# Start-up of the attention pipeline: split wmod load and modulation rows, moved gate, bias-bound and token-scale steps

A Trainium2 kernel in raw Bass, reviewed for correctness before it was run.

## The reference

~~~python
import numpy as np
import jax
import jax.numpy as jnp
def _softmax(x, axis=-1):
    return jax.nn.softmax(x, axis=axis)
def _gelu(x):
    return jax.nn.gelu(x, approximate=True)
def _silu(x):
    return jax.nn.silu(x)
def _sigmoid(x):
    return jax.nn.sigmoid(x)
def _layernorm(x, axis=-1, eps=1e-05):
    m = jnp.mean(x, axis=axis, keepdims=True)
    v = jnp.var(x, axis=axis, keepdims=True)
    return (x - m) / jnp.sqrt(v + eps)
def _scatter_add(tgt, idx, src, axis=0):
    return tgt.at[idx].add(src)
def _segment_sum(src, seg, n):
    return jax.ops.segment_sum(src, seg, n)
kernel_name = 'mk_adaln_d1_jaxref_r4_20a058'
def setup_inputs(seed: int=0):
    np.random.seed(seed)
    _w = jnp.asarray
    def _L0_attn_setup():
        import jax, jax.numpy as jnp
        import numpy as np
        EPS = 1e-06
        key = jax.random.key(seed)
        ks = jax.random.split(key, 8)
        B, S, D = (4, 512, 256)
        sc = 1.0 / np.sqrt(D)
        return {'x_seq': jax.random.normal(ks[0], (B, S, D), jnp.float32), 'Wq': jax.random.normal(ks[1], (D, D), jnp.float32) * sc, 'bq': jax.random.normal(ks[2], (D,), jnp.float32) * 0.01, 'Wk': jax.random.normal(ks[3], (D, D), jnp.float32) * sc, 'bk': jax.random.normal(ks[4], (D,), jnp.float32) * 0.01, 'Wv': jax.random.normal(ks[5], (D, D), jnp.float32) * sc, 'bv': jax.random.normal(ks[6], (D,), jnp.float32) * 0.01, 'gamma': jnp.float32(0.9)}
    _L0_attn_in = _L0_attn_setup()
    def _L0_ffn_setup():
        import jax, jax.numpy as jnp
        import numpy as np
        D_MODEL, D_FF, N_EXP = (256, 1024, 8)
        key = jax.random.key(seed)
        ks = jax.random.split(key, 8)
        s = lambda fan_in: 1.0 / np.sqrt(fan_in)
        x = jax.random.normal(ks[0], (4, 512, D_MODEL), dtype=jnp.float32)
        Wr = jax.random.uniform(ks[1], (N_EXP, D_MODEL), jnp.float32, -s(D_MODEL), s(D_MODEL))
        br = jax.random.uniform(ks[2], (N_EXP,), jnp.float32, -s(D_MODEL), s(D_MODEL))
        W1 = jax.random.uniform(ks[3], (N_EXP, D_FF, D_MODEL), jnp.float32, -s(D_MODEL), s(D_MODEL))
        b1 = jax.random.uniform(ks[4], (N_EXP, D_FF), jnp.float32, -s(D_MODEL), s(D_MODEL))
        W2 = jax.random.uniform(ks[5], (N_EXP, D_MODEL, D_FF), jnp.float32, -s(D_FF), s(D_FF))
        b2 = jax.random.uniform(ks[6], (N_EXP, D_MODEL), jnp.float32, -s(D_FF), s(D_FF))
        return {'x': x, 'Wr': Wr, 'br': br, 'W1': W1, 'b1': b1, 'W2': W2, 'b2': b2}
    _L0_ffn_in = _L0_ffn_setup()
    _L0_c = _w((lambda *s: np.random.randn(*s).astype(np.float32) * 0.05)(2, 256))
    _L0_wmod = _w((lambda *s: np.random.randn(*s).astype(np.float32) * 0.05)(256, 6 * 256) * 256 ** (-0.5))
    _d = {'L0_attn_x_seq': _L0_attn_in['x_seq'], 'L0_attn_Wq': _L0_attn_in['Wq'], 'L0_attn_bq': _L0_attn_in['bq'], 'L0_attn_Wk': _L0_attn_in['Wk'], 'L0_attn_bk': _L0_attn_in['bk'], 'L0_attn_Wv': _L0_attn_in['Wv'], 'L0_attn_bv': _L0_attn_in['bv'], 'L0_attn_gamma': _L0_attn_in['gamma'], 'L0_ffn_Wr': _L0_ffn_in['Wr'], 'L0_ffn_br': _L0_ffn_in['br'], 'L0_ffn_W1': _L0_ffn_in['W1'], 'L0_ffn_b1': _L0_ffn_in['b1'], 'L0_ffn_W2': _L0_ffn_in['W2'], 'L0_ffn_b2': _L0_ffn_in['b2'], 'L0_c': _L0_c, 'L0_wmod': _L0_wmod}
    _x0 = _d['L0_attn_x_seq']
    _d['L0_attn_x_seq'] = jax.random.normal(jax.random.fold_in(jax.random.key(seed), 1), (2, 2048, 256), dtype=_x0.dtype)
    del _x0
    return _d
def reference(L0_attn_x_seq, L0_attn_Wq, L0_attn_bq, L0_attn_Wk, L0_attn_bk, L0_attn_Wv, L0_attn_bv, L0_attn_gamma, L0_ffn_Wr, L0_ffn_br, L0_ffn_W1, L0_ffn_b1, L0_ffn_W2, L0_ffn_b2, L0_c, L0_wmod):
    def _L0_attn_ref(x_seq, Wq, bq, Wk, bk, Wv, bv, gamma):
        import jax, jax.numpy as jnp
        import numpy as np
        EPS = 1e-06
        B, S, D = x_seq.shape
        q = jax.nn.relu(jnp.einsum('bsd,ed->bse', x_seq, Wq) + bq)
        k = jax.nn.relu(jnp.einsum('bsd,ed->bse', x_seq, Wk) + bk)
        v = jnp.einsum('bsd,ed->bse', x_seq, Wv) + bv
        def step(carry, qkv):
            s, z = carry
            q_t, k_t, v_t = qkv
            s = gamma * s + jnp.einsum('bi,bj->bij', k_t, v_t)
            z = gamma * z + k_t
            num = jnp.einsum('bi,bij->bj', q_t, s)
            denom = jnp.sum(q_t * z, axis=-1, keepdims=True) + EPS
            return ((s, z), num / denom)
        s0 = jnp.zeros((B, D, D), x_seq.dtype)
        z0 = jnp.zeros((B, D), x_seq.dtype)
        qkv = (jnp.swapaxes(q, 0, 1), jnp.swapaxes(k, 0, 1), jnp.swapaxes(v, 0, 1))
        _, ys = jax.lax.scan(step, (s0, z0), qkv)
        return jnp.swapaxes(ys, 0, 1)
    def _L0_ffn_ref(x, Wr, br, W1, b1, W2, b2):
        import jax, jax.numpy as jnp
        import numpy as np
        D_MODEL, D_FF, N_EXP = (256, 1024, 8)
        B, S, D = x.shape
        xf = x.reshape(-1, D)
        logits = xf @ Wr.T + br
        expert_idx = jnp.argmax(logits, axis=-1)
        h = jax.nn.relu(jnp.einsum('td,efd->etf', xf, W1) + b1[:, None, :])
        y = jnp.einsum('etf,edf->etd', h, W2) + b2[:, None, :]
        out = y[expert_idx, jnp.arange(xf.shape[0])]
        return out.reshape(B, S, D)
    x = L0_attn_x_seq
    mod = (_silu(L0_c) @ L0_wmod).reshape(L0_c.shape[0], 6, 1, -1)
    sa, ca, ga, sb, cb, gb = (mod[:, 0], mod[:, 1], mod[:, 2], mod[:, 3], mod[:, 4], mod[:, 5])
    ga = (2 * (ga >= 0) - 1) * jnp.maximum(jnp.abs(ga), 0.25)
    gb = (2 * (gb >= 0) - 1) * jnp.maximum(jnp.abs(gb), 0.25)
    h = _layernorm(x, axis=-1) * (1 + ca) + sa
    x = x + ga * _L0_attn_ref(h, L0_attn_Wq, L0_attn_bq, L0_attn_Wk, L0_attn_bk, L0_attn_Wv, L0_attn_bv, L0_attn_gamma)
    h = _layernorm(x, axis=-1) * (1 + cb) + sb
    x = x + gb * _L0_ffn_ref(h, L0_ffn_Wr, L0_ffn_br, L0_ffn_W1, L0_ffn_b1, L0_ffn_W2, L0_ffn_b2)
    return x
_drawn_inputs = setup_inputs
def setup_inputs(seed=0):
    import zlib
    import numpy as np
    out = dict(_drawn_inputs(seed))
    spreads = {}
    factors = {'L0_attn_Wq': 5.674,
     'L0_attn_bq': 8.0,
     'L0_attn_Wk': 4.985,
     'L0_attn_bk': 8.0,
     'L0_attn_bv': 8.0,
     'L0_ffn_br': 3.467,
     'L0_ffn_b1': 8.0,
     'L0_ffn_b2': 8.0}
    for name, (base, spread) in spreads.items():
        noise = np.random.default_rng([zlib.crc32(name.encode()), seed]).standard_normal(out[name].shape)
        drawn = base * np.exp(spread * noise) if base else spread * noise
        out[name] = jnp.asarray(drawn.astype(out[name].dtype))
    for name, factor in factors.items():
        out[name] = (out[name] * factor).astype(out[name].dtype)
    return out
~~~

## The kernel before

This version passed the check below.

Parts that the change does not touch are left out, as marked.

~~~python
from contextlib import ExitStack
import numpy as np
import concourse.bass as bass
from concourse import mybir
F32 = mybir.dt.float32
F16 = mybir.dt.float16
I32 = mybir.dt.int32
ALU = mybir.AluOpType
ACT = mybir.ActivationFunctionType
AX_X, AX_XY = mybir.AxisListType.X, mybir.AxisListType.XY
P = 128
B, S, D = 2, 2048, 256
DK = D // P
NE, F = 8, 1024
FK = F // P
NTOK = B * S
NCH = NTOK // P
NT = NCH + NE - 1
DZ = D + 1
LN_EPS, DEN_EPS = 1e-5, 1e-6
INIT = B * (DK + 1) + 3
LOAD, STATS, NORM, XPOSE, PROJ, SCORE, ATTEND, NORM2, XPOSE2, LOGIT = -6, -3, -2, -1, 0, 1, 2, 3, 4, 5
COLS = {}
# ... lines 24 to 28 left out
NCONST = _at
NM = 2 * NE
MW = DK * F
TOP = 14
EXPONENT = 0x7F800000
EXP_ONE = 1 << 23
HID_SCALE = 2.0 ** -23
def constants():
# ... lines 37 to 51 left out
    return c
def need(eng, sem, count):
    if isinstance(count, int) and count <= 0:
        return
    eng.wait_ge(sem, count)
def slots(eng, unroll, first, loop, last, slot):
    for k in range(first, loop[0]):
# ... lines 59 to 74 left out
ATT = (B, -3, (4, 13), 18)
ATT_S = (B, -3, (4, 4), 18)
FFN = (4, -1, (2, 9), 9)
MAX, HI, LO = 0, 1, 2
PIECES, STAGES = 4, 4
def build(nc, x, wqkv, bqk, bvb, gamma, wr, brb, w_raw, b1, b2b, c_t, wmod, consts, out):
    rows = nc.dram_tensor("token_rows", [NTOK, 2 * D], F32, kind="Internal").ap()
    mods = nc.dram_tensor("mod_rows", [1, B * 4 * D], F32, kind="Internal").ap()
    with ExitStack() as ctx:
        def sb(name, shape, dt=F32):
            return ctx.enter_context(nc.sbuf_tensor(name, shape, dt))
        def sem(name):
            return ctx.enter_context(nc.semaphore(name))
        bank = {n: ctx.enter_context(nc.psum_tensor(f"ps_{n}", [P, 512], F32))
# ... lines 89 to 160 left out
        spare = w[:, 10:13].rearrange("p m i c -> p (m i c)").bitcast(F32)
        wmod_sb = spare[:, 0:DK * 6 * D].rearrange("p (k m) -> p k m", k=DK)
        _o = DK * 6 * D
        c_sb = spare[:, _o:_o + 4].rearrange("p (k b) -> p k b", k=DK)
        c_exp = spare[:, _o + 4:_o + 8].rearrange("p (k b) -> p k b", k=DK)
        c_silu = spare[:, _o + 8:_o + 12].rearrange("p (k b) -> p k b", k=DK)
        sign_sb = spare[0:B, _o + 16:_o + 16 + D]
        mag_sb = spare[0:B, _o + 16 + D:_o + 16 + 2 * D]
        raw_sb = spare[0:B, _o + 16 + 2 * D:_o + 16 + 3 * D]
        mod2_sb = spare[0:B, _o + 16 + 3 * D:_o + 16 + 7 * D]
        raw_w = w[:].rearrange("p m i c -> p m (i c)").bitcast(F32)
        gamma_sb, fixed = small[:, 0:1], small[:, 8:11]
        x_scale, x_unscale = small[:, 12:13], small[:, 13:14]
        b1_max, b1_all = small[:, 16:16 + NE], small[:, 24:24 + NE]
        piece_max, w_most, all_max = small[:, 52:52 + PIECES], small[:, 34:35], small[:, 35:36]
        bits, x_most = small[:, 36:37], small[:, 40:44]
        hid_unit, y_unit = small[:, 44:45], small[:, 45:46]
        c16 = sb("c16", [P, 3 * P + NT], F16)
        before16, ones16 = c16[:, 0:P], c16[:, P:2 * P]
        slot_no16, tile_no16 = c16[:, 2 * P:3 * P], c16[:, 3 * P:3 * P + NT]
        def con(name):
            a, b = COLS[name]
            return cst[:, a:b]
        ident = con("ident")
        s_const, s_x = sem("constants_landed"), [sem(f"x_landed_{b}") for b in range(B)]
        s_cmod, s_gamma, s_wqkv, s_misc = (sem("c_wmod_landed"), sem("gamma_landed"), sem("wqkv_landed"),
                                           sem("biases_landed"))
        s_wraw, s_c = sem("w_raw_landed"), sem("c_landed")
        (s_wmaxh, s_wboth, s_wmax, s_wbits, s_wscale, s_whi, s_wlo) = map(sem, (
            "w_max_halves", "w_max_lane", "w_max_all", "w_scale_step", "w_scale_ready", "w_hi_ready", "w_lo_ready"))
        s_ready = sem("tile_constants_all_ready")
        s_w1 = sem("w1_half_copied")
        s_gpart, s_gate = sem("gate_part_ready"), sem("gate_ready")
        s_modd, s_modl, s_bound, s_bmax, s_xstep, s_xscale, s_c16, s_hhi, s_hlo, s_thi, s_tlo = map(sem, (
            "mod_rows_in_dram", "mod_rows_landed", "b1_max_lane", "b1_max_all", "x_scale_step", "x_scale_ready",
            "consts16_ready", "hid_hi_ready", "hid_lo_ready", "tok_hi_ready", "tok_lo_ready"))
        s_cexp, s_csilu, s_modt, s_modt_ready = (sem("c_exp_ready"), sem("c_silu_ready"), sem("mod_t_done"),
                                                 sem("mod_t_ready"))
        s_modb, s_modb_ready, s_setup = sem("mod_rows_done"), sem("mod_rows_ready"), sem("setup_step")
        s_pow = sem("power_step")
        s_marks = sem("marks")
        s_decay, s_init = sem("decay_ready"), sem("state_cleared")
        (s_st1, s_mv1, s_rs1s, s_rs1, s_xn1, s_xt, s_ht) = map(sem, (
            "stats1", "mean_var1", "rstd1_step", "rstd1", "xn1_ready", "x_transposed", "h_t_ready"))
        (s_qkp, s_vp, s_q, s_k, s_qg, s_v) = map(sem, (
            "qk_projected", "v_projected", "q_ready", "k_ready", "qg_ready", "v_ready"))
        (s_kx, s_kg, s_sc, s_att) = map(sem, ("k_transposed", "kg_ready", "scores_done", "att_ready"))
        (s_o, s_kv, s_state, s_den, s_rden, s_atn, s_x1) = map(sem, (
            "attended_done", "kv_done", "state_ready", "den_ready", "rden_ready", "attended_ready", "x1_ready"))
        (s_st2, s_mv2, s_rs2s, s_rs2, s_xn2, s_h2s, s_h2) = map(sem, (
            "stats2", "mean_var2", "rstd2_step", "rstd2", "xn2_ready", "h2_step", "h2_ready"))
        (s_h2x, s_h2t, s_lg, s_lgr) = map(sem, ("h2_transposed", "h2_t_ready", "logits_done", "logits_ready"))
        s_sx = [sem(f"x1_stored_{b}") for b in range(B)]
        s_sh = [sem(f"h2_stored_{b}") for b in range(B)]
# ... lines 215 to 245 left out
        def part_piece(m, part, i):
            return piece(w[:, bass.ds(m, 1), part, :].rearrange("p a c -> p (a c)"), i)
        def load_matrix(eng, m):
            alone(eng, (s_wraw, 16 * m), (s_wlo, m - STAGES + 1))
            eng.dma_start(raw_w[:, bass.ds(landing(m), 1), :].rearrange("p a c -> p (a c)"),
                          w_raw[bass.ds(m, 1)].rearrange("a p c -> p (a c)")).then_inc(s_wraw, 16)
        def token_row(g, r):
            return r * S + g * P
        @block.sync
        def _(sp):
            sp.dma_start(c_sb, c_t).then_inc(s_c, 16)
            def slot(k, u):
                if it := att_item(k, u, LOAD):
                    n, g, r = it
                    alone(sp, (s_x[r], g * 16), (s_x1, n - 7))
                    sp.dma_start(x_sb[:, r, bass.ds(g % 4, 1), :].rearrange("p a d -> p (a d)"),
                                 x[bass.ds(token_row(g, r), P), :]).then_inc(s_x[r], 16)
                    if isinstance(n, int) and n == 0:
                        sp.dma_start(cst[:], consts).then_inc(s_const, 16)
                    if isinstance(n, int) and n == 1:
                        sp.dma_start(wqkv_sb[:], wqkv).then_inc(s_wqkv, 16)
                        sp.dma_start(bqk_sb[:], bqk).then_inc(s_wqkv, 16)
                        sp.dma_start(bv_sb[:], bvb).then_inc(s_misc, 16)
                        sp.dma_start(wr_sb[:], wr).then_inc(s_misc, 16)
                        sp.dma_start(br_sb[:], brb).then_inc(s_misc, 16)
                        sp.dma_start(b1_sb[:], b1).then_inc(s_misc, 16)
                        sp.dma_start(b2_sb[:], b2b).then_inc(s_misc, 16)
                if u == 1 and isinstance(k, int) and -2 <= k < STAGES - 2:
                    load_matrix(sp, k + 2)
                if u == 0 and (not isinstance(k, int) or STAGES - 1 <= k < NM - 1):
                    load_matrix(sp, k + 1)
                if it := att_item(k, u, ATTEND):
                    n, g, r = it
                    alone(sp, (s_sx[r], g * 16), (s_x1, n + 1))
                    sp.dma_start(rows[bass.ds(token_row(g, r), P), 0:D], x1_sb[:, r, :]).then_inc(s_sx[r], 16)
                if isinstance(k, int) and (k, u) == (0, 0):
                    sp.wait_ge(s_modb_ready, 1)
                    sp.dma_start(mods.rearrange("a (b m) -> (a b) m", b=B), mod2_sb).then_inc(s_modd, 16)
                    sp.wait_ge(s_modd, 16)
                    sp.dma_start(mod_rows_sb[:].rearrange("p b m d -> p (b m d)"),
                                 mods.to_broadcast([P, B * 4 * D])).then_inc(s_modl, 16)
                if it := att_item(k, u, NORM2):
                    n, g, r = it
                    alone(sp, (s_sh[r], g * 16), (s_h2, n + 1))
                    sp.dma_start(rows[bass.ds(token_row(g, r), P), D:2 * D], h2[:, r, :]).then_inc(s_sh[r], 16)
            slots(sp, *ATT, slot)
        @block.gpsimd
        def _(pool):
# ... lines 294 to 297 left out
            def inverse_deviation(n, r, s_mv, mv, rs, s_step, s_free, s_ready):
                pool.wait_ge(s_mv, n + 1)
                need(pool, s_free, n - 1)
                pool.tensor_tensor(rs[:, r, 0:1], mv[:, r, 1:2], fixed[:, 1:2], ALU.add).then_inc(s_step, 1)
                pool.wait_ge(s_step, 3 * n + 1)
                pool.tensor_tensor(rs[:, r, 1:2], rs[:, r, 0:1], fixed[:, 0:1], ALU.pow).then_inc(s_step, 1)
                pool.wait_ge(s_step, 3 * n + 2)
                pool.tensor_tensor(rs[:, r, 3:4], mv[:, r, 0:1], rs[:, r, 1:2], ALU.mult).then_inc(s_step, 1)
                pool.wait_ge(s_step, 3 * n + 3)
                pool.tensor_tensor(rs[:, r, 2:3], rs[:, r, 3:4], fixed[:, 2:3], ALU.mult).then_inc(s_ready, 1)
            for i, value in enumerate((-0.5, LN_EPS, -1.0)):
                pool.memset(fixed[:, i:i + 1], value).then_inc(s_init, 1)
            pool.wait_ge(s_init, INIT)
            def slot(k, u):
                if isinstance(k, int) and (k, u) == (-1, 1):
                    pool.wait_ge(s_bound, 1)
                    pool.partition_all_reduce(b1_all, b1_max, P, bass.bass_isa.ReduceOp.max).then_inc(s_bmax, 1)
                if it := att_item(k, u, NORM):
                    n, g, r = it
                    inverse_deviation(n, r, s_mv1, mv1, rs1, s_rs1s, s_xn1, s_rs1)
                if it := att_item(k, u, NORM2):
                    n, g, r = it
                    inverse_deviation(n, r, s_mv2, mv2, rs2, s_rs2s, s_xn2, s_rs2)
                    if isinstance(n, int) and n == 0:
                        pool.wait_ge(s_modl, 16)
                    pool.wait_ge(s_xn2, n + 1)
                    need(pool, s_h2x, n - 1)
                    need(pool, s_sh[r], 16 * g)
                    pool.tensor_tensor(xn2[:, r, :], xn2[:, r, :], scale_b[:, r, :], ALU.mult).then_inc(s_h2s, 1)
                    pool.wait_ge(s_h2s, n + 1)
                    pool.tensor_tensor(h2[:, r, :], xn2[:, r, :], shift_b[:, r, :], ALU.add).then_inc(s_h2, 1)
                if u == 0 and (m := matrix_at(k, MAX + 1)) is not None:
                    alone(pool, (s_wboth, m + 1))
                    pool.partition_all_reduce(all_max, w_most, P, bass.bass_isa.ReduceOp.max).then_inc(s_wmax, 1)
                if it := att_item(k, u, PROJ):
                    n, g, r = it
                    if isinstance(n, int) and n == 0:
                        pool.wait_ge(s_decay, 1)
                    pool.wait_ge(s_q, n + 1)
                    need(pool, s_o, n - 1)
                    pool.tensor_tensor(qg_t[:, r], q_t[:, r],
                                       power[:].unsqueeze(1).to_broadcast([P, DK, P]),
                                       ALU.mult).then_inc(s_qg, 1)
            slots(pool, *ATT, slot)
            for b in range(B):
                pool.wait_ge(s_sx[b], 16 * (NCH // B))
                pool.wait_ge(s_sh[b], 16 * (NCH // B))
            pool.wait_ge(s_x1, NCH)
            pool.memset(tok, 0.0).then_inc(s_idx, 1)
            pool.wait_ge(s_idx, 1)
            pool.wait_ge(s_routed, 1)
            def slot(k, u):
                if it := ffn_item(k, u, -1):
# ... lines 351 to 353 left out
                    pool.tensor_tensor(gate_now[:, r, :], gate_part[:, r % 2, 0, :], gate_part[:, r % 2, 1, :],
                                       ALU.add).then_inc(s_gate, 1)
                if it := ffn_item(k, u, 1):
                    n, g, r = it
# ... lines 358 to 361 left out
                    pool.tensor_tensor(done_rows[:, r % 2, :], done_rows[:, r % 2, :], tok[:, r, 0:D],
                                       ALU.add).then_inc(s_done, 1)
                    alone(pool, (s_preps, n + 1), (s_done, n + 1))
                    pool.indirect_dma_start(out, bass.IndirectOffsetOnAxis(idx_out[:, r % 2:r % 2 + 1], 0),
                                            done_rows[:, r % 2, :], None, bounds_check=NTOK - 1,
                                            oob_is_err=False).then_inc(s_out[r % 2], 16)
                if it := ffn_item(k, u, -3):
# ... lines 369 to 377 left out
                    pool.tensor_tensor(b1_now[:, r, :], b1_of.rearrange("p a f -> p (a f)"),
                                       w_scale[:, bass.ds(m, 1)].to_broadcast([P, FK]), ALU.mult).then_inc(s_prep, 1)
                    pool.tensor_tensor(scale_now[:, r, 0:1], w_unscale[:, bass.ds(m, 1)],
                                       w_unscale[:, bass.ds(m + 1, 1)], ALU.mult).then_inc(s_prep, 1)
                    pool.wait_ge(s_prep, 2 * n + 2)
                    pool.tensor_tensor(b1_now[:, r, :], b1_now[:, r, :], hid_unit.to_broadcast([P, FK]), ALU.mult)
                    pool.tensor_tensor(scale_now[:, r, 1:2], scale_now[:, r, 0:1], y_unit,
                                       ALU.mult).then_inc(s_ready, 1)
            slots(pool, *FFN, slot)
            for r in range(2):
                pool.wait_ge(s_out[r], 16 * ((NT + 1 - r) // 2))
        @block.scalar
        def _(act):
            act.dma_start(gamma_sb, gamma).then_inc(s_gamma, 16)
            act.dma_start(wmod_sb, wmod).then_inc(s_cmod, 16)
            act.wait_ge(s_c, 16)
            act.activation(c_exp, c_sb, ACT.Exp, scale=-1.0).then_inc(s_cexp, 1)
            def hi_piece(k, u, j):
                if (m := matrix_at(k, HI + 1 - u)) is not None:
                    i = 2 * (1 - u) + j
                    if i == 0:
                        act.wait_ge(s_wscale, m + 1)
                        if isinstance(m, int) and m > NM - STAGES:
                            act.wait_ge(s_wlo, m)
                    act.activation(part_piece(m, 0, i), raw_piece(m, i), ACT.Copy,
                                   scale=w_scale[:, bass.ds(m, 1)]).then_inc(s_whi, 1)
            def slot(k, u):
                if it := att_item(k, u, SCORE):
# ... lines 406 to 408 left out
                    act.activation(kg[:, r, :], bank["k"][:, 0:D], ACT.Copy,
                                   scale=decay[:, P - 1:P]).then_inc(s_kg, 1)
                if it := att_item(k, u, NORM2):
                    n, g, r = it
# ... lines 413 to 492 left out
        def _(dve):
            steps = [0]
            def step(ins):
                steps[0] += 1
                ins.then_inc(s_setup, 1)
                dve.wait_ge(s_setup, steps[0])
            dve.wait_ge(s_cexp, 1)
            step(dve.tensor_scalar(c_exp, c_exp, 1.0, None, ALU.add))
            step(dve.reciprocal(c_exp, c_exp))
            step(dve.tensor_tensor(c_silu, c_sb, c_exp, ALU.mult))
            dve.memset(small[:, 50:51], 0.0).then_inc(s_csilu, 1)
            dve.wait_ge(s_const, 16)
            dve.wait_ge(s_gamma, 16)
            step(dve.tensor_tensor_scan(decay[:], gamma_sb.to_broadcast([P, P]), con("ident"), 0.0, ALU.mult, ALU.add))
            dve.tensor_tensor_scan(power[:], gamma_sb.to_broadcast([P, P]), con("ones"), 1.0,
                                   ALU.mult, ALU.mult).then_inc(s_decay, 1)
            dve.wait_ge(s_decay, 1)
            def first_stats(k, u):
                if it := att_item(k, u, STATS):
                    n, g, r = it
                    dve.wait_ge(s_x[r], 16 * (g + 1))
                    dve.bn_stats(st1[:, r, :], x_sb[:, r, g % 4, :]).then_inc(s_st1, 1)
            def first_mean_var(k, u):
# ... lines 516 to 520 left out
            def mod_widths():
                dve.wait_ge(s_modt, 1)
                m = bank["k"][:, 0:4 * B].rearrange("p (m b) -> p m b", b=B)
                dve.tensor_copy(mod_t[:, 0:DK, :], m[:, 0:DK, :])
                dve.tensor_scalar(mod_t[:, DK:2 * DK, :], m[:, DK:2 * DK, :], 1.0, None,
                                  ALU.add).then_inc(s_modt_ready, 1)
            def mod_rows():
                def gate(to, src):
                    step(dve.tensor_copy(raw_sb, src))
                    step(dve.tensor_scalar(sign_sb, raw_sb, 0.0, 2.0, ALU.is_ge, ALU.mult))
                    step(dve.scalar_tensor_tensor(mag_sb, raw_sb, -1.0, raw_sb, ALU.mult, ALU.max))
                    step(dve.tensor_scalar(mag_sb, mag_sb, 0.25, None, ALU.max))
                    step(dve.scalar_tensor_tensor(to, sign_sb, -1.0, mag_sb, ALU.add, ALU.mult))
                dve.wait_ge(s_modb, 1)
                gate(mod2_sb[:, 0:D], bank["kv0"][0:B, 0:D])
                step(dve.tensor_copy(mod2_sb[:, D:2 * D], bank["kv0"][0:B, D:2 * D]))
                step(dve.tensor_scalar(mod2_sb[:, 2 * D:3 * D], bank["kv1"][0:B, 0:D], 1.0, None, ALU.add))
                gate(mod2_sb[:, 3 * D:4 * D], bank["kv1"][0:B, D:2 * D])
                dve.memset(small[:, 51:52], 0.0).then_inc(s_modb_ready, 1)
            def b1_bound():
                dve.wait_ge(s_misc, 80)
                dve.tensor_reduce(b1_max, b1_sb[:], AX_X, ALU.max, apply_absolute_value=True).then_inc(s_bound, 1)
            def scale_of(largest, scale, unscale, s_step, base, s_to):
                dve.tensor_scalar(bits.bitcast(I32), largest.bitcast(I32), EXPONENT, None,
                                  ALU.bitwise_and).then_inc(s_step, 1)
                dve.wait_ge(s_step, base + 1)
                dve.tensor_scalar(scale.bitcast(I32), bits.bitcast(I32), -1.0, float((TOP + 254) * EXP_ONE),
                                  ALU.mult, ALU.add)
                dve.tensor_scalar(unscale.bitcast(I32), bits.bitcast(I32), float(-TOP * EXP_ONE), None,
                                  ALU.add).then_inc(s_to, 1)
            def token_scale():
                dve.wait_ge(s_modl, 16)
                step(dve.tensor_reduce(x_most[:, 0:1], scale_b, AX_XY, ALU.max, apply_absolute_value=True))
                step(dve.tensor_reduce(x_most[:, 1:2], shift_b, AX_XY, ALU.max, apply_absolute_value=True))
                step(dve.scalar_tensor_tensor(x_most[:, 2:3], x_most[:, 0:1], float(D) ** 0.5, x_most[:, 1:2],
                                              ALU.mult, ALU.add))
                step(dve.tensor_scalar(x_most[:, 3:4], x_most[:, 2:3], 2.0 ** -60, None, ALU.max))
                scale_of(x_most[:, 3:4], x_scale, x_unscale, s_xstep, 0, s_xscale)
                dve.wait_ge(s_xscale, 1)
                step(dve.tensor_scalar(hid_unit, x_scale, HID_SCALE, None, ALU.mult))
                step(dve.tensor_scalar(y_unit, x_unscale, 1.0 / HID_SCALE, None, ALU.mult))
                step(dve.memset(w_floor[:], 2.0 ** -60))
                dve.wait_ge(s_bmax, 1)
                step(dve.tensor_scalar(w_floor[:, 0:NM:2], b1_all, hid_unit, 2.0, ALU.mult, ALU.mult))
                step(dve.tensor_scalar(w_floor[:], w_floor[:], 2.0 ** -60, None, ALU.max))
            def consts16():
                dve.tensor_copy(c16[:, 0:P], con("before"))
                dve.tensor_copy(c16[:, P:2 * P], con("ones"))
                step(dve.tensor_copy(c16[:, 2 * P:3 * P + NT], cst[:, COLS["slot_no"][0]:COLS["tile_no"][1]]))
            def max_piece(k, u, j):
                if (m := matrix_at(k, MAX)) is None:
                    return
                i = 2 * u + j
                if i == 0:
                    dve.wait_ge(s_wraw, 16 * (m + 1))
                last = dve.tensor_reduce(piece_max[:, i:i + 1], raw_piece(m, i), AX_X, ALU.max,
                                         apply_absolute_value=True)
                if i == PIECES - 1:
                    last.then_inc(s_wmaxh, 1)
                    dve.wait_ge(s_wmaxh, 2 * m + 1)
                    dve.tensor_reduce(w_most, piece_max, AX_X, ALU.max).then_inc(s_wmaxh, 1)
                    dve.wait_ge(s_wmaxh, 2 * m + 2)
                    dve.tensor_tensor(w_most, w_most, w_floor[:, bass.ds(m, 1)], ALU.max).then_inc(s_wboth, 1)
            def lo_piece(k, u, j):
                if (m := matrix_at(k, LO)) is None:
# ... lines 586 to 592 left out
            def slot(k, u):
                attend, score = att_item(k, u, ATTEND), att_item(k, u, SCORE)
                if attend:
                    n, g, r = attend
                    if n == 0:
                        dve.wait_ge(s_modl, 16)
                    dve.wait_ge(s_o, n + 1)
                    dve.tensor_scalar(den[:, r, 0:1], bank["o"][:, D:DZ], DEN_EPS, None, ALU.add).then_inc(s_den, 1)
                first_stats(k, u)
                if attend:
# ... lines 603 to 610 left out
                if score:
                    n = score[0]
                    dve.wait_ge(s_sc, n + 1)
                    need(dve, s_o, n - 1)
                    dve.tensor_tensor(att[:, score[2], :], bank["va"][:, D:D + P], decay[:], ALU.mult).then_inc(s_att, 1)
                if attend:
                    n, g, r = attend
# ... lines 618 to 620 left out
                    dve.tensor_tensor(x1_sb[:, r, :], attended[:, r, :], x_sb[:, r, g % 4, :],
                                      ALU.add).then_inc(s_x1, 1)
                    dve.wait_ge(s_kv, n + 1)
                    for h in range(DK):
                        last = dve.scalar_tensor_tensor(state[:, r, h, 0:DZ], state[:, r, h, 0:DZ],
                                                        power[:, P - 1:P], bank[f"kv{h}"][:, 0:DZ],
                                                        ALU.mult, ALU.add)
                    last.then_inc(s_state, 1)
                    dve.wait_ge(s_x1, n + 1)
                    dve.bn_stats(st2[:, r, :], x1_sb[:, r, :]).then_inc(s_st2, 1)
                if (k, u) == (0, 1):
                    token_scale()
                max_piece(k, u, 0)
                if attend:
                    need(dve, s_rs2, n - 1)
                    dve.wait_ge(s_st2, n + 1)
                    dve.bn_aggr(mv2[:, r, :], st2[:, r, :]).then_inc(s_mv2, 1)
                if it := att_item(k, u, LOGIT):
                    n, g, r = it
                    dve.wait_ge(s_lg, n + 1)
                    dve.tensor_tensor(logits[:, n, :], bank["h"][:, D:D + NE], br_sb[:], ALU.add).then_inc(s_lgr, 1)
                if it := att_item(k, u, PROJ):
                    n, g, r = it
# ... lines 644 to 646 left out
                    need(dve, s_kv, n - 1)
                    dve.tensor_tensor(v_ext[:, r, 0:D], bank["va"][:, 0:D], bv_sb[:], ALU.add).then_inc(s_v, 1)
                lo_piece(k, u, 1)
                if u == 0 and (m := matrix_at(k, HI)) is not None:
                    dve.wait_ge(s_wmax, m + 1)
                    scale_of(all_max, w_scale[:, m:m + 1], w_unscale[:, m:m + 1], s_wbits, m, s_wscale)
                if (k, u) == (-1, 0):
                    mod_widths()
                    b1_bound()
                    mod_rows()
                if (k, u) == (0, 0):
                    consts16()
                max_piece(k, u, 1)
            slots(dve, *ATT_S, slot)
            hops = [0]
            def hop(ins):
                hops[0] += 1
                ins.then_inc(s_route, 1)
                dve.wait_ge(s_route, hops[0])
# ... lines 666 to 711 left out
            hop(dve.tensor_tensor(place, place, chosen16, ALU.mult))
            hop(dve.tensor_reduce(pos, place.rearrange("p (e n) -> p n e", e=NE), AX_X, ALU.add))
            hop(dve.tensor_copy(pos_i, pos))
            hop(dve.tensor_scalar(pos_tile, pos_i, 7, None, ALU.arith_shift_right))
            hop(dve.tensor_scalar(pos_slot_i, pos_i, P - 1, None, ALU.bitwise_and))
            hop(dve.tensor_copy(pos_slot, pos_slot_i))
            hop(dve.tensor_tensor(hot_tile, pos_tile.unsqueeze(2).to_broadcast([P, NCH, NT]),
                                  con("tile_no").unsqueeze(1).to_broadcast([P, NCH, NT]), ALU.is_equal))
            dve.tensor_scalar(in_tile[:, :, 1, :], hot_tile, con("lane"), None, ALU.mult)
            hop(dve.tensor_tensor(in_tile[:, :, 0, :], hot_tile,
                                  con("chunk_less").unsqueeze(2).to_broadcast([P, NCH, NT]), ALU.mult))
            for n in range(NCH):
                last = dve.tensor_scalar(in_slot[:, n, :], slot_no16, pos_slot[:, n:n + 1], None, ALU.is_equal)
                if n % (NCH // 4) == NCH // 4 - 1:
                    last.then_inc(s_bits, 1)
            hop(dve.tensor_tensor(late[:, :, 0:NE - 1], con("tile_no").unsqueeze(2).to_broadcast([P, NT, NE - 1]),
                                  upto_tile[:, 0:NE - 1].unsqueeze(1).to_broadcast([P, NT, NE - 1]), ALU.is_ge))
            hop(dve.tensor_reduce(tile_f, late[:, :, 0:NE - 1], AX_X, ALU.add))
            hop(dve.tensor_scalar(tile_matrix[:], tile_f, 2.0, None, ALU.mult))
            dve.wait_ge(s_ids, 1)
            hop(dve.tensor_scalar(token_f, bank["x"][:, 0:NT], float(P), float(NTOK), ALU.mult, ALU.add))
            hop(dve.tensor_tensor(token_f, token_f, bank["x"][:, NT:2 * NT], ALU.add))
            hop(dve.tensor_copy(slot_token[:], token_f))
            hop(dve.tensor_scalar(slot_late[:], token_f, float(S), None, ALU.is_ge))
            dve.tensor_scalar(slot_early[:], token_f, float(S), None, ALU.is_lt).then_inc(s_routed, 1)
            dve.wait_ge(s_idx, 1)
            def hidden_lo(n, r, h):
                dve.wait_ge(s_hhi, 2 * n + h + 1)
                dve.tensor_tensor(hid_parts[:, r % 2, 1, 4 * h:4 * h + 4, :], hid[:, 4 * h:4 * h + 4, :],
                                  hid_parts[:, r % 2, 0, 4 * h:4 * h + 4, :], ALU.subtract).then_inc(s_hlo, 1)
            def last_tile(it):
                return isinstance(it[0], int) and it[0] == NT - 1
            def copy_w1(m, n, i):
                if i == 1:
# ... lines 746 to 750 left out
            def slot(k, u):
# ... lines 752 to 767 left out
                if it := ffn_item(k, u, 1):
                    n, g, r = it
                    alone(dve, (s_out[r % 2], 16 * (2 * g + r // 2)), (s_y, n + 1))
                    m = dve.value_load(tile_matrix[0:1, bass.ds(n, 1)], min_val=0, max_val=NM - 2)
                    b2_of = b2_sb[:].rearrange("p e (a d) -> p (e a) d", a=2)[:, bass.ds(m, 2), :]
                    dve.scalar_tensor_tensor(done_rows[:, r % 2, :], bank["o"][:, 0:D], scale_now[:, r, 1:2],
                                             b2_of.rearrange("p a d -> p (a d)"), ALU.mult, ALU.add).then_inc(s_ys, 1)
                    dve.wait_ge(s_gate, n + 1)
                    dve.wait_ge(s_ys, 2 * n + 1)
                    dve.tensor_tensor(done_rows[:, r % 2, :], done_rows[:, r % 2, :], gate_now[:, r, :],
                                      ALU.mult).then_inc(s_ys, 1)
            slots(dve, *FFN, slot)
        @block.tensor
        def _(pe):
            pe.wait_ge(s_csilu, 1)
            pe.wait_ge(s_cmod, 16)
            for m in range(2 * DK):
                for k in range(DK):
                    last = pe.matmul(bank["k"][:, m * B:(m + 1) * B], wmod_sb[:, k, m * P:(m + 1) * P],
                                     c_silu[:, k, :], start=(k == 0), stop=(k == DK - 1))
            last.then_inc(s_modt, 1)
            for i in range(2):
                for k in range(DK):
                    last = pe.matmul(bank[f"kv{i}"][0:B, :], c_silu[:, k, :], wmod_sb[:, k, (i + 1) * 512:(i + 2) * 512],
                                     start=(k == 0), stop=(k == DK - 1))
            last.then_inc(s_modb, 1)
            def slot(k, u):
                if it := att_item(k, u, ATTEND):
                    n, g, r = it
                    if isinstance(n, int) and n == 0:
                        pe.wait_ge(s_init, INIT)
                        pe.wait_ge(s_modb_ready, 1)
                    pe.wait_ge(s_att, n + 1)
                    pe.wait_ge(s_v, n + 1)
                    need(pe, s_atn, n)
                    pe.matmul(bank["o"][:, 0:DZ], att[:, r, :], v_ext[:, r, 0:DZ], start=True, stop=False)
                    pe.wait_ge(s_qg, n + 1)
                    need(pe, s_state, n - 1)
# ... lines 806 to 811 left out
                    for h in range(DK):
                        last = pe.matmul(bank[f"kv{h}"][:, 0:DZ], kg[:, r, h * P:(h + 1) * P], v_ext[:, r, 0:DZ],
                                         start=True, stop=True)
                    last.then_inc(s_kv, 1)
                if it := att_item(k, u, LOGIT):
# ... lines 817 to 822 left out
                if it := att_item(k, u, SCORE):
# ... lines 824 to 826 left out
                    for h in range(DK):
                        last = pe.transpose(bank["k"][:, h * P:(h + 1) * P], k_t[:, r, h, :], ident)
                    last.then_inc(s_kx, 1)
                    pe.wait_ge(s_v, n + 1)
# ... lines 831 to 834 left out
                if it := att_item(k, u, PROJ):
                    n, g, r = it
                    if isinstance(n, int) and n == 0:
                        pe.wait_ge(s_wqkv, 32)
                    pe.wait_ge(s_ht, n + 1)
                    need(pe, s_k, n)
# ... lines 841 to 846 left out
                    last.then_inc(s_qkp, 1)
                    need(pe, s_att, n)
                    for h in range(DK):
                        last = pe.matmul(bank["va"][:, 0:D], h_t[:, r, h, :], wqkv_sb[:, 2, h, :],
                                         start=(h == 0), stop=(h == DK - 1))
                    last.then_inc(s_vp, 1)
                if it := att_item(k, u, XPOSE2):
                    n, g, r = it
                    pe.wait_ge(s_h2, n + 1)
                    need(pe, s_h2t, n)
                    need(pe, s_lgr, n)
                    for h in range(DK):
                        last = pe.transpose(bank["h"][:, h * P:(h + 1) * P], h2[:, r, h * P:(h + 1) * P], ident)
                    last.then_inc(s_h2x, 1)
                if it := att_item(k, u, XPOSE):
                    n, g, r = it
                    if isinstance(n, int) and n == 0:
                        pe.wait_ge(s_const, 16)
                    pe.wait_ge(s_xn1, n + 1)
                    need(pe, s_ht, n)
                    for h in range(DK):
                        last = pe.transpose(bank["x"][:, h * P:(h + 1) * P], xn1[:, r, h * P:(h + 1) * P], ident)
                    last.then_inc(s_xt, 1)
            slots(pe, *ATT, slot)
            pe.wait_ge(s_chosen, 1)
            pe.matmul(bank["qk"][:, 0:NE * NCH], before16, chosen16, start=True, stop=True)
            pe.matmul(bank["va"][:, 0:NE * NCH], ones16, chosen16, start=True, stop=True).then_inc(s_rank, 1)
            for n in range(NCH):
                if n % (NCH // 4) == 0:
# ... lines 876 to 917 left out
def kernel(L0_attn_x_seq, L0_attn_Wq, L0_attn_bq, L0_attn_Wk, L0_attn_bk, L0_attn_Wv, L0_attn_bv, L0_attn_gamma,
# ... lines 919 to 948 left out
    for name, a in laid.items():
        a = np.ascontiguousarray(a)
        arrays[f"in_{name}"] = a
        args.append(nc.dram_tensor(f"in_{name}", a.shape, mybir.dt.from_np(a.dtype), kind="ExternalInput").ap())
    args.append(nc.dram_tensor("out_rows", (NTOK, D), F32, kind="ExternalOutput").ap())
# ... lines 954 to 957 left out
~~~

## The change

The change shortens the path to the first attention chunks. wmod lands in three parts on three semaphores. The width modulation runs first, and the row modulations run in slots (0, 0) and (0, 1), so that only the first gate is ready early. The token bound is taken from the two modulation rows and spread by a partition all-reduce, rather than read back from the broadcast rows. The b2 load moves off the common bias semaphore and is awaited only before the expert phase.

~~~diff
--- before.py
+++ after.py
@@ -172,9 +172,9 @@
         gamma_sb, fixed = small[:, 0:1], small[:, 8:11]
         x_scale, x_unscale = small[:, 12:13], small[:, 13:14]
         b1_max, b1_all = small[:, 16:16 + NE], small[:, 24:24 + NE]
         piece_max, w_most, all_max = small[:, 52:52 + PIECES], small[:, 34:35], small[:, 35:36]
-        bits, x_most = small[:, 36:37], small[:, 40:44]
+        bits, x_most, x_all = small[:, 36:37], small[:, 40:44], small[:, 56:58]
         hid_unit, y_unit = small[:, 44:45], small[:, 45:46]
         c16 = sb("c16", [P, 3 * P + NT], F16)
         before16, ones16 = c16[:, 0:P], c16[:, P:2 * P]
         slot_no16, tile_no16 = c16[:, 2 * P:3 * P], c16[:, 3 * P:3 * P + NT]
@@ -182,10 +182,12 @@
             a, b = COLS[name]
             return cst[:, a:b]
         ident = con("ident")
         s_const, s_x = sem("constants_landed"), [sem(f"x_landed_{b}") for b in range(B)]
-        s_cmod, s_gamma, s_wqkv, s_misc = (sem("c_wmod_landed"), sem("gamma_landed"), sem("wqkv_landed"),
-                                           sem("biases_landed"))
+        s_cmod = [sem(f"wmod_part_landed_{i}") for i in range(3)]
+        s_gamma, s_wqkv, s_misc, s_b2 = (sem("gamma_landed"), sem("wqkv_landed"), sem("biases_landed"),
+                                         sem("b2_landed"))
+        s_xbound, s_xmost, s_xall = sem("x_bound_cleared"), sem("x_bound_lane"), sem("x_bound_all")
         s_wraw, s_c = sem("w_raw_landed"), sem("c_landed")
         (s_wmaxh, s_wboth, s_wmax, s_wbits, s_wscale, s_whi, s_wlo) = map(sem, (
             "w_max_halves", "w_max_lane", "w_max_all", "w_scale_step", "w_scale_ready", "w_hi_ready", "w_lo_ready"))
         s_ready = sem("tile_constants_all_ready")
@@ -268,23 +270,26 @@
                         sp.dma_start(bv_sb[:], bvb).then_inc(s_misc, 16)
                         sp.dma_start(wr_sb[:], wr).then_inc(s_misc, 16)
                         sp.dma_start(br_sb[:], brb).then_inc(s_misc, 16)
                         sp.dma_start(b1_sb[:], b1).then_inc(s_misc, 16)
-                        sp.dma_start(b2_sb[:], b2b).then_inc(s_misc, 16)
                 if u == 1 and isinstance(k, int) and -2 <= k < STAGES - 2:
                     load_matrix(sp, k + 2)
                 if u == 0 and (not isinstance(k, int) or STAGES - 1 <= k < NM - 1):
                     load_matrix(sp, k + 1)
                 if it := att_item(k, u, ATTEND):
                     n, g, r = it
                     alone(sp, (s_sx[r], g * 16), (s_x1, n + 1))
                     sp.dma_start(rows[bass.ds(token_row(g, r), P), 0:D], x1_sb[:, r, :]).then_inc(s_sx[r], 16)
-                if isinstance(k, int) and (k, u) == (0, 0):
-                    sp.wait_ge(s_modb_ready, 1)
-                    sp.dma_start(mods.rearrange("a (b m) -> (a b) m", b=B), mod2_sb).then_inc(s_modd, 16)
-                    sp.wait_ge(s_modd, 16)
-                    sp.dma_start(mod_rows_sb[:].rearrange("p b m d -> p (b m d)"),
-                                 mods.to_broadcast([P, B * 4 * D])).then_inc(s_modl, 16)
+                if isinstance(k, int) and k == 0:
+                    i, (a, b) = u + 1, ((0, D), (D, 4 * D))[u]
+                    sp.wait_ge(s_modb_ready, i)
+                    sp.dma_start(mods.rearrange("a (b m) -> (a b) m", b=B)[:, a:b], mod2_sb[:, a:b]).then_inc(s_modd, 16)
+                    sp.wait_ge(s_modd, 16 * i)
+                    sp.dma_start(mod_rows_sb[:].rearrange("p b m d -> p b (m d)")[:, :, a:b],
+                                 mods.rearrange("a (b m) -> a b m", b=B)[:, :, a:b].to_broadcast([P, B, b - a])
+                                 ).then_inc(s_modl, 16)
+                if isinstance(k, int) and (k, u) == (1, 0):
+                    sp.dma_start(b2_sb[:], b2b).then_inc(s_b2, 16)
                 if it := att_item(k, u, NORM2):
                     n, g, r = it
                     alone(sp, (s_sh[r], g * 16), (s_h2, n + 1))
                     sp.dma_start(rows[bass.ds(token_row(g, r), P), D:2 * D], h2[:, r, :]).then_inc(s_sh[r], 16)
@@ -308,19 +313,16 @@
             for i, value in enumerate((-0.5, LN_EPS, -1.0)):
                 pool.memset(fixed[:, i:i + 1], value).then_inc(s_init, 1)
             pool.wait_ge(s_init, INIT)
             def slot(k, u):
-                if isinstance(k, int) and (k, u) == (-1, 1):
-                    pool.wait_ge(s_bound, 1)
-                    pool.partition_all_reduce(b1_all, b1_max, P, bass.bass_isa.ReduceOp.max).then_inc(s_bmax, 1)
                 if it := att_item(k, u, NORM):
                     n, g, r = it
                     inverse_deviation(n, r, s_mv1, mv1, rs1, s_rs1s, s_xn1, s_rs1)
                 if it := att_item(k, u, NORM2):
                     n, g, r = it
                     inverse_deviation(n, r, s_mv2, mv2, rs2, s_rs2s, s_xn2, s_rs2)
                     if isinstance(n, int) and n == 0:
-                        pool.wait_ge(s_modl, 16)
+                        pool.wait_ge(s_modl, 32)
                     pool.wait_ge(s_xn2, n + 1)
                     need(pool, s_h2x, n - 1)
                     need(pool, s_sh[r], 16 * g)
                     pool.tensor_tensor(xn2[:, r, :], xn2[:, r, :], scale_b[:, r, :], ALU.mult).then_inc(s_h2s, 1)
@@ -337,8 +339,13 @@
                     need(pool, s_o, n - 1)
                     pool.tensor_tensor(qg_t[:, r], q_t[:, r],
                                        power[:].unsqueeze(1).to_broadcast([P, DK, P]),
                                        ALU.mult).then_inc(s_qg, 1)
+                if isinstance(k, int) and (k, u) == (0, 1):
+                    pool.wait_ge(s_bound, 1)
+                    pool.partition_all_reduce(b1_all, b1_max, P, bass.bass_isa.ReduceOp.max).then_inc(s_bmax, 1)
+                    pool.wait_ge(s_xmost, 1)
+                    pool.partition_all_reduce(x_all, x_most[:, 0:2], P, bass.bass_isa.ReduceOp.max).then_inc(s_xall, 1)
             slots(pool, *ATT, slot)
             for b in range(B):
                 pool.wait_ge(s_sx[b], 16 * (NCH // B))
                 pool.wait_ge(s_sh[b], 16 * (NCH // B))
@@ -388,9 +395,10 @@
                 pool.wait_ge(s_out[r], 16 * ((NT + 1 - r) // 2))
         @block.scalar
         def _(act):
             act.dma_start(gamma_sb, gamma).then_inc(s_gamma, 16)
-            act.dma_start(wmod_sb, wmod).then_inc(s_cmod, 16)
+            for i, (a, b) in enumerate(((0, 2 * D), (2 * D, 3 * D), (3 * D, 6 * D))):
+                act.dma_start(wmod_sb[:, :, a:b], wmod[:, :, a:b]).then_inc(s_cmod[i], 16)
             act.wait_ge(s_c, 16)
             act.activation(c_exp, c_sb, ACT.Exp, scale=-1.0).then_inc(s_cexp, 1)
             def hi_piece(k, u, j):
                 if (m := matrix_at(k, HI + 1 - u)) is not None:
@@ -500,14 +508,17 @@
             step(dve.tensor_scalar(c_exp, c_exp, 1.0, None, ALU.add))
             step(dve.reciprocal(c_exp, c_exp))
             step(dve.tensor_tensor(c_silu, c_sb, c_exp, ALU.mult))
             dve.memset(small[:, 50:51], 0.0).then_inc(s_csilu, 1)
-            dve.wait_ge(s_const, 16)
-            dve.wait_ge(s_gamma, 16)
-            step(dve.tensor_tensor_scan(decay[:], gamma_sb.to_broadcast([P, P]), con("ident"), 0.0, ALU.mult, ALU.add))
-            dve.tensor_tensor_scan(power[:], gamma_sb.to_broadcast([P, P]), con("ones"), 1.0,
-                                   ALU.mult, ALU.mult).then_inc(s_decay, 1)
-            dve.wait_ge(s_decay, 1)
+            dve.memset(x_most, 0.0).then_inc(s_xbound, 1)
+            def powers():
+                dve.wait_ge(s_const, 16)
+                dve.wait_ge(s_gamma, 16)
+                step(dve.tensor_tensor_scan(decay[:], gamma_sb.to_broadcast([P, P]), con("ident"), 0.0,
+                                            ALU.mult, ALU.add))
+                dve.tensor_tensor_scan(power[:], gamma_sb.to_broadcast([P, P]), con("ones"), 1.0,
+                                       ALU.mult, ALU.mult).then_inc(s_decay, 1)
+                dve.wait_ge(s_decay, 1)
             def first_stats(k, u):
                 if it := att_item(k, u, STATS):
                     n, g, r = it
                     dve.wait_ge(s_x[r], 16 * (g + 1))
@@ -523,23 +534,30 @@
                 m = bank["k"][:, 0:4 * B].rearrange("p (m b) -> p m b", b=B)
                 dve.tensor_copy(mod_t[:, 0:DK, :], m[:, 0:DK, :])
                 dve.tensor_scalar(mod_t[:, DK:2 * DK, :], m[:, DK:2 * DK, :], 1.0, None,
                                   ALU.add).then_inc(s_modt_ready, 1)
-            def mod_rows():
-                def gate(to, src):
-                    step(dve.tensor_copy(raw_sb, src))
-                    step(dve.tensor_scalar(sign_sb, raw_sb, 0.0, 2.0, ALU.is_ge, ALU.mult))
-                    step(dve.scalar_tensor_tensor(mag_sb, raw_sb, -1.0, raw_sb, ALU.mult, ALU.max))
-                    step(dve.tensor_scalar(mag_sb, mag_sb, 0.25, None, ALU.max))
-                    step(dve.scalar_tensor_tensor(to, sign_sb, -1.0, mag_sb, ALU.add, ALU.mult))
+            def gate(to, src):
+                step(dve.tensor_copy(raw_sb, src))
+                step(dve.tensor_scalar(sign_sb, raw_sb, 0.0, 2.0, ALU.is_ge, ALU.mult))
+                step(dve.scalar_tensor_tensor(mag_sb, raw_sb, -1.0, raw_sb, ALU.mult, ALU.max))
+                step(dve.tensor_scalar(mag_sb, mag_sb, 0.25, None, ALU.max))
+                return dve.scalar_tensor_tensor(to, sign_sb, -1.0, mag_sb, ALU.add, ALU.mult)
+            def first_gate():
                 dve.wait_ge(s_modb, 1)
-                gate(mod2_sb[:, 0:D], bank["kv0"][0:B, 0:D])
-                step(dve.tensor_copy(mod2_sb[:, D:2 * D], bank["kv0"][0:B, D:2 * D]))
-                step(dve.tensor_scalar(mod2_sb[:, 2 * D:3 * D], bank["kv1"][0:B, 0:D], 1.0, None, ALU.add))
-                gate(mod2_sb[:, 3 * D:4 * D], bank["kv1"][0:B, D:2 * D])
+                gate(mod2_sb[:, 0:D], bank["o"][0:B, 0:D]).then_inc(s_modb_ready, 1)
+                dve.wait_ge(s_modb_ready, 1)
+            def other_rows():
+                dve.wait_ge(s_modb, 2)
+                dve.tensor_copy(mod2_sb[:, D:2 * D], bank["kv0"][0:B, 0:D])
+                dve.tensor_scalar(mod2_sb[:, 2 * D:3 * D], bank["kv0"][0:B, D:2 * D], 1.0, None, ALU.add)
+                step(gate(mod2_sb[:, 3 * D:4 * D], bank["kv1"][0:B, 0:D]))
+                dve.wait_ge(s_xbound, 1)
+                dve.tensor_reduce(x_most[0:B, 0:1], mod2_sb[:, 2 * D:3 * D], AX_X, ALU.max, apply_absolute_value=True)
+                dve.tensor_reduce(x_most[0:B, 1:2], mod2_sb[:, D:2 * D], AX_X, ALU.max,
+                                  apply_absolute_value=True).then_inc(s_xmost, 1)
                 dve.memset(small[:, 51:52], 0.0).then_inc(s_modb_ready, 1)
             def b1_bound():
-                dve.wait_ge(s_misc, 80)
+                dve.wait_ge(s_misc, 64)
                 dve.tensor_reduce(b1_max, b1_sb[:], AX_X, ALU.max, apply_absolute_value=True).then_inc(s_bound, 1)
             def scale_of(largest, scale, unscale, s_step, base, s_to):
                 dve.tensor_scalar(bits.bitcast(I32), largest.bitcast(I32), EXPONENT, None,
                                   ALU.bitwise_and).then_inc(s_step, 1)
@@ -548,12 +566,10 @@
                                   ALU.mult, ALU.add)
                 dve.tensor_scalar(unscale.bitcast(I32), bits.bitcast(I32), float(-TOP * EXP_ONE), None,
                                   ALU.add).then_inc(s_to, 1)
             def token_scale():
-                dve.wait_ge(s_modl, 16)
-                step(dve.tensor_reduce(x_most[:, 0:1], scale_b, AX_XY, ALU.max, apply_absolute_value=True))
-                step(dve.tensor_reduce(x_most[:, 1:2], shift_b, AX_XY, ALU.max, apply_absolute_value=True))
-                step(dve.scalar_tensor_tensor(x_most[:, 2:3], x_most[:, 0:1], float(D) ** 0.5, x_most[:, 1:2],
+                dve.wait_ge(s_xall, 1)
+                step(dve.scalar_tensor_tensor(x_most[:, 2:3], x_all[:, 0:1], float(D) ** 0.5, x_all[:, 1:2],
                                               ALU.mult, ALU.add))
                 step(dve.tensor_scalar(x_most[:, 3:4], x_most[:, 2:3], 2.0 ** -60, None, ALU.max))
                 scale_of(x_most[:, 3:4], x_scale, x_unscale, s_xstep, 0, s_xscale)
                 dve.wait_ge(s_xscale, 1)
@@ -627,10 +643,8 @@
                                                         ALU.mult, ALU.add)
                     last.then_inc(s_state, 1)
                     dve.wait_ge(s_x1, n + 1)
                     dve.bn_stats(st2[:, r, :], x1_sb[:, r, :]).then_inc(s_st2, 1)
-                if (k, u) == (0, 1):
-                    token_scale()
                 max_piece(k, u, 0)
                 if attend:
                     need(dve, s_rs2, n - 1)
                     dve.wait_ge(s_st2, n + 1)
@@ -649,14 +663,18 @@
                 lo_piece(k, u, 1)
                 if u == 0 and (m := matrix_at(k, HI)) is not None:
                     dve.wait_ge(s_wmax, m + 1)
                     scale_of(all_max, w_scale[:, m:m + 1], w_unscale[:, m:m + 1], s_wbits, m, s_wscale)
-                if (k, u) == (-1, 0):
+                if (k, u) == (-2, 1):
                     mod_widths()
+                    powers()
+                if (k, u) == (0, 0):
+                    first_gate()
                     b1_bound()
-                    mod_rows()
-                if (k, u) == (0, 0):
+                if (k, u) == (0, 1):
+                    other_rows()
                     consts16()
+                    token_scale()
                 max_piece(k, u, 1)
             slots(dve, *ATT_S, slot)
             hops = [0]
             def hop(ins):
@@ -734,8 +752,9 @@
             hop(dve.tensor_copy(slot_token[:], token_f))
             hop(dve.tensor_scalar(slot_late[:], token_f, float(S), None, ALU.is_ge))
             dve.tensor_scalar(slot_early[:], token_f, float(S), None, ALU.is_lt).then_inc(s_routed, 1)
             dve.wait_ge(s_idx, 1)
+            dve.wait_ge(s_b2, 16)
             def hidden_lo(n, r, h):
                 dve.wait_ge(s_hhi, 2 * n + h + 1)
                 dve.tensor_tensor(hid_parts[:, r % 2, 1, 4 * h:4 * h + 4, :], hid[:, 4 * h:4 * h + 4, :],
                                   hid_parts[:, r % 2, 0, 4 * h:4 * h + 4, :], ALU.subtract).then_inc(s_hlo, 1)
@@ -779,25 +798,25 @@
             slots(dve, *FFN, slot)
         @block.tensor
         def _(pe):
             pe.wait_ge(s_csilu, 1)
-            pe.wait_ge(s_cmod, 16)
+            pe.wait_ge(s_cmod[0], 16)
             for m in range(2 * DK):
                 for k in range(DK):
                     last = pe.matmul(bank["k"][:, m * B:(m + 1) * B], wmod_sb[:, k, m * P:(m + 1) * P],
                                      c_silu[:, k, :], start=(k == 0), stop=(k == DK - 1))
             last.then_inc(s_modt, 1)
-            for i in range(2):
+            def mod_rows(name, a, b):
                 for k in range(DK):
-                    last = pe.matmul(bank[f"kv{i}"][0:B, :], c_silu[:, k, :], wmod_sb[:, k, (i + 1) * 512:(i + 2) * 512],
+                    last = pe.matmul(bank[name][0:B, 0:b - a], c_silu[:, k, :], wmod_sb[:, k, a:b],
                                      start=(k == 0), stop=(k == DK - 1))
-            last.then_inc(s_modb, 1)
+                return last
             def slot(k, u):
                 if it := att_item(k, u, ATTEND):
                     n, g, r = it
                     if isinstance(n, int) and n == 0:
                         pe.wait_ge(s_init, INIT)
-                        pe.wait_ge(s_modb_ready, 1)
+                        pe.wait_ge(s_modb_ready, 2)
                     pe.wait_ge(s_att, n + 1)
                     pe.wait_ge(s_v, n + 1)
                     need(pe, s_atn, n)
                     pe.matmul(bank["o"][:, 0:DZ], att[:, r, :], v_ext[:, r, 0:DZ], start=True, stop=False)
@@ -849,8 +868,15 @@
                     for h in range(DK):
                         last = pe.matmul(bank["va"][:, 0:D], h_t[:, r, h, :], wqkv_sb[:, 2, h, :],
                                          start=(h == 0), stop=(h == DK - 1))
                     last.then_inc(s_vp, 1)
+                if isinstance(k, int) and (k, u) == (0, 0):
+                    pe.wait_ge(s_cmod[1], 16)
+                    mod_rows("o", 2 * D, 3 * D).then_inc(s_modb, 1)
+                if isinstance(k, int) and (k, u) == (0, 1):
+                    pe.wait_ge(s_cmod[2], 16)
+                    mod_rows("kv0", 3 * D, 5 * D)
+                    mod_rows("kv1", 5 * D, 6 * D).then_inc(s_modb, 1)
                 if it := att_item(k, u, XPOSE2):
                     n, g, r = it
                     pe.wait_ge(s_h2, n + 1)
                     need(pe, s_h2t, n)
~~~

## The check

The check is the build for the chip, then a run in the instruction-level simulator with its race detector on. The run must end, and the outputs must be finite and agree with the reference within bounds. The ways it can end:

A. it passes
B. a data race: two accesses to the same memory (SBUF, PSUM or DRAM) that nothing orders, a PSUM bank conflict among them
C. a semaphore race: a wait that different increments can meet, or an increment or clear that is not ordered with a wait and can change what the wait sees
D. deadlock or hang: instructions wait on each other for ever, whether the build finds the cycle, the simulator stops, or the run times out
E. NaN or inf turns up in an output or on the way
F. wrong values: finite, but they differ from the reference by more than the check allows
G. a read of memory that was never written or still holds another tile's data, or an access out of bounds
H. the build refuses the kernel: no space, an operand or instruction that the hardware rules do not allow, or a check of the builder such as low-precision accumulation
I. the chip stops the program with an error

## The review, before the run

Slot arithmetic: item n of a stage runs at 2k+u = n + stage. So PROJ n=0 is slot (0,0), SCORE n=0 is (0,1) and ATTEND n=0 is (1,0).

**Bias loads (`s_misc`), least trusted.** SP issues bv, wr, br and b1 at LOAD n=1, all on `s_misc`. The total is now 64, and `dve.wait_ge(s_misc, 64)` matches it. That wait sits in `b1_bound()`, the only visible wait on `s_misc`.

Before, `b1_bound()` ran in slot (-1,0), ahead of every bias use. Now it runs in the (0,0) block, which comes after the PROJ block of the same slot. PROJ n=0 does `dve.tensor_tensor(v_ext[:, r, 0:D], bank["va"][:, 0:D], bv_sb[:], ALU.add)`. DVE therefore reads `bv_sb` before it waits for the load.

The PROJ chain through PE orders `wqkv` and `bqk` (`pe.wait_ge(s_wqkv, 32)`), but not bv. DVE has waited on `s_x` and `s_wraw`, which later SP loads increment. The Trainium skill's page on DMA bandwidth and descriptors says completion is not FIFO per issuing engine, so those waits may prove nothing about bv.

Three PROJ lines are not shown. An unchanged wait for 80 there would now hang. That would not make the new order sound. The load probably lands in time, so the values would be right, but likely nothing orders the two accesses.

`wr_sb` and `br_sb` are first used at (2,1), after the wait. `b2_sb` has its own `s_b2`, awaited before the FFN slots.

**`s_modl`, second suspect.** Two broadcasts now add 16 each. DVE at ATTEND n=0 waits for 16, meaning the first. SP issues the second after `s_modb_ready` 2 and `s_modd` 32, with no wait on `s_modl` between them. Partial increments of both can make 16. `s_x`, `s_sx` and `s_sh` here use `alone`. This ambiguity is real, but it comes at (1,0), later than the bv read. Pool waits for the full 32.

**wmod and PSUM.**
- Three parts use three semaphores, each awaited by PE before use.
- Bank o holds ga, kv0 holds sb and cb (512 columns, one bank), and kv1 holds gb. The DVE copies match the order of `mod`.
- ATTEND n=0 waits for `s_modb_ready` 2 before it writes o, kv0 or kv1.
- Bank k's mod_t is read at (-2,1); the transposes at (0,1) follow `s_ht`.

**decay and power.** `powers()` runs at the end of (-2,1). Mean and variance n=1 comes later on DVE, and its chain through Pool reaches ACT before SCORE n=0. Pool waits for `s_decay`.

**Token scale.** `x_most` is cleared, rows 0 and 1 get the maxima, and the all-reduce gives the same maximum over both batches as before. `w_floor` is written before `max_piece(0, 1, 1)` reads it. `x_all` uses columns 56:58, clear of `piece_max` at 52:56. The width of `small` is not shown.

**Deadlock.** At (0,0) PE finishes PROJ n=0, then the first gate's matmul; DVE waits in that order. At (0,1) PE needs `s_att` 1, which DVE gives before `other_rows`. Pool needs `s_bound` from (0,0) and `s_xmost` from `other_rows`, then releases `token_scale`. No cycle.

**Scratch in `w[:, 10:13]`.** It is now used until (0,1). The visible waits suggest raw matrices land in slots 13 and up, and matrix 10 is split near k=11. Safe.

**DRAM `mods`.** The two halves use disjoint columns, and `s_modd` is awaited before each broadcast.

**Numerics.** The gate algebra and the bound are unchanged.

Chances: A 12%, B 57%, C 18%, D 6%, E 1%, F 1%, G 3%, H 2%, I 0%.
Forecast: B.

## The result

The version failed with a semaphore race.

~~~text
SemaphoreRace: DVE (I-3021) waits for semaphore $127 mod_rows_landed >= 16, which can be met by SP (I-96) (incremented it to 16) and also by SP (I-108) (incremented it to 32): on hardware the wait may pass after either.
~~~

## The repair

A later version passed the same check. Against the failing version:

~~~diff
--- before.py
+++ after.py
@@ -276,18 +276,20 @@
                 if u == 0 and (not isinstance(k, int) or STAGES - 1 <= k < NM - 1):
                     load_matrix(sp, k + 1)
                 if it := att_item(k, u, ATTEND):
                     n, g, r = it
                     alone(sp, (s_sx[r], g * 16), (s_x1, n + 1))
                     sp.dma_start(rows[bass.ds(token_row(g, r), P), 0:D], x1_sb[:, r, :]).then_inc(s_sx[r], 16)
                 if isinstance(k, int) and k == 0:
                     i, (a, b) = u + 1, ((0, D), (D, 4 * D))[u]
                     sp.wait_ge(s_modb_ready, i)
+                    if u == 1:
+                        sp.wait_ge(s_modl, 16)
                     sp.dma_start(mods.rearrange("a (b m) -> (a b) m", b=B)[:, a:b], mod2_sb[:, a:b]).then_inc(s_modd, 16)
                     sp.wait_ge(s_modd, 16 * i)
                     sp.dma_start(mod_rows_sb[:].rearrange("p b m d -> p b (m d)")[:, :, a:b],
                                  mods.rearrange("a (b m) -> a b m", b=B)[:, :, a:b].to_broadcast([P, B, b - a])
                                  ).then_inc(s_modl, 16)
                 if isinstance(k, int) and (k, u) == (1, 0):
                     sp.dma_start(b2_sb[:], b2b).then_inc(s_b2, 16)
                 if it := att_item(k, u, NORM2):
                     n, g, r = it
~~~

## Why

The change turned one broadcast into `mod_rows_sb` into two. The new block in `sp` runs for `k == 0` with `u` 0 and 1, so `i` is 1 and 2. Each pass ends with a broadcast that does `.then_inc(s_modl, 16)`, so `mod_rows_landed` goes to 16 and then to 32. In the old code a single broadcast made 16 the full count.

Before the second broadcast SP waits for `s_modb_ready` 2 and `s_modd` 32. The first says that DVE has filled the other rows. The second says that the store to `mods` has finished. Neither says that the first broadcast has landed, and SP never waits on `s_modl`. Both broadcasts can therefore be in flight together.

DVE still has `dve.wait_ge(s_modl, 16)` under `if n == 0:` in its attend part. With `ATTEND` = 2 and two sub-slots per trip, item 0 falls at (1, 0). `other_rows()`, which gives the second `s_modb_ready`, is at (0, 1) and earlier in DVE's program. So the second broadcast may already be released when DVE reaches the wait.

The value 16 is meant to say that columns `0:D` are there. The message states the ambiguity: the wait can be met by I-96, which made the value 16, and by I-108, which made it 32. These two values match the two broadcasts. Pool's `pool.wait_ge(s_modl, 32)` is sound, because it asks for the total of both.

The repair adds two lines for `u == 1`: `if u == 1:` and `sp.wait_ge(s_modl, 16)`. They stand before the second store and therefore before the second broadcast. When SP reaches them only the first broadcast has been issued, so 16 means that all of it has landed. The second can add nothing earlier. DVE's wait for 16 is then met by the first broadcast alone.

This is a cure and not a silencing, since it puts a real order between the two transfers. It adds no visible cycle: the first broadcast waits for the first gate at (0, 0) and for its own store, and neither needs the second part. The diff holds nothing else, so both lines belong to the cure.

The added wait could stand just before the second broadcast, after the `s_modd` wait, and still order the increments (not run). Separate semaphores for the two parts would also remove the ambiguity (not run). So would a DVE wait for 32, at the price of the early start (not run).

The evidence does not settle what orders DVE's read of `bv_sb`. The repair leaves every line of that path alone and the repaired version passes, so the check found no fault there. Whether a left-out line or something else gives the order cannot be seen. The message also does not show whether the early wait would have given wrong values in this run.

## On a chip

It could do harm on a chip: DVE could pass the wait on increments mixed from both broadcasts and go on before the first part of `mod_rows_sb` has fully landed. This rests on the Trainium skill's page "DMA: Bandwidth & Descriptors", which says the up to 16 engines of a DMA finish independently and reports stale reads on trn2 when two DMAs in flight shared one semaphore. How likely it is here, with a store to DRAM and its wait between the two broadcasts, is not shown.

## The review in hindsight

The review named the cause and chose another letter. It wrote of the two broadcasts: "SP issues the second after `s_modb_ready` 2 and `s_modd` 32, with no wait on `s_modl` between them. Partial increments of both can make 16." It called this real, then gave C 18% and B 57%.

The step that misled the forecast is "DVE therefore reads `bv_sb` before it waits for the load." It took the wait in `b1_bound()` as the only order, although the review itself noted "Three PROJ lines are not shown." The forecast thus rested in part on lines that could not be read. The later version passed with that path untouched.

The `s_modl` fault needed no hidden line beyond the slot rule, which the review had worked out. The `.then_inc(s_modl, 16)` that runs twice, the lack of an SP wait on `s_modl` and DVE's `dve.wait_ge(s_modl, 16)` were all printed. A fault closed by printed code deserved more weight than one that depended on omitted code. Ranking by program position, "later than the bv read", helped only if the bv suspicion was true.

## What to carry to other kernels

When one DMA is split into several on the same semaphore, recheck every wait on it. For a wait on less than the new total, check what keeps the next transfer from being issued before the earlier transfer's full count has arrived, such as the issuer's own wait for that count. A wait on another semaphore between the two, such as that of a store on fewer DMA engines, need not order the first transfer's completion. Where that order is not wanted, the DMA page's advice is one semaphore per transfer in flight.
